# A change to a kernel

A Trainium2 kernel in raw Bass. Each change is traced through the code before it is run; then its result is given, and at the end why.

## The inputs

From the reference program:

~~~python
kernel_name = 'mk_xattn_ffn_d2_seqx_r8_b74d92'
~~~

The reference program's inputs, by name, type and shape:

~~~text
x: float32 [8, 128, 128]
ctx_1024: float32 [8, 128, 128]
L0_xattn_Wq1: float32 [128, 512]
L0_xattn_Wk1: float32 [128, 512]
L0_xattn_Wv1: float32 [128, 512]
L0_xattn_Wq2: float32 [128, 512]
L0_xattn_Wk2: float32 [128, 512]
L0_xattn_Wv2: float32 [128, 512]
L0_xattn_alpha_attn: float32 []
L0_xattn_Wout: float32 [512, 128]
L0_xattn_bout: float32 [128]
L0_ffn_Wg: float32 [128, 8]
L0_ffn_We: float32 [128, 128]
L0_ffn_be: float32 [128]
L1_xattn_Wq: float32 [128, 512]
L1_xattn_Wk: float32 [128, 512]
L1_xattn_Wv: float32 [128, 512]
L1_xattn_Wo: float32 [512, 128]
L1_xattn_bo: float32 [128]
L1_ffn_router_w: float32 [8, 128]
L1_ffn_W1: float32 [8, 128, 512]
L1_ffn_b1: float32 [8, 512]
L1_ffn_W2: float32 [8, 512, 128]
L1_ffn_b2: float32 [8, 128]
~~~

## The kernel

This version passes the check below. Parts that the changes do not touch are left out, as marked.

~~~python
from contextlib import ExitStack
import concourse.bass as bass
from concourse import mybir
ALU = mybir.AluOpType
ACT = mybir.ActivationFunctionType
AX = mybir.AxisListType
F32 = mybir.dt.float32
BF16 = mybir.dt.bfloat16
I32 = mybir.dt.int32
U32 = mybir.dt.uint32
F16 = mybir.dt.float16
EPS = 1e-5
def two_layers(nc, x, ctx_1024, L0_xattn_Wq1, L0_xattn_Wk1, L0_xattn_Wv1, L0_xattn_Wq2, L0_xattn_Wk2,
               L0_xattn_Wv2, L0_xattn_alpha_attn, L0_xattn_Wout, L0_xattn_bout, L0_ffn_Wg, L0_ffn_We,
               L0_ffn_be, L1_xattn_Wq, L1_xattn_Wk, L1_xattn_Wv, L1_xattn_Wo, L1_xattn_bo,
               L1_ffn_router_w, L1_ffn_W1, L1_ffn_b1, L1_ffn_W2, L1_ffn_b2, out):
    NT, P, D = x.shape
    INNER = L0_xattn_Wq1.shape[1]
    DH = 64
    H = INNER // DH
    C = INNER // P
    E = L0_ffn_Wg.shape[1]
    FF = L1_ffn_W1.shape[2]
    FC = FF // P
    T = NT * P
    SCALE = float(DH) ** -0.5
    CAP0 = T // E
    CAP1 = -(-(T * 5) // (E * 4))
    REM = CAP1 - P
    GR = -(-(E - 1) * REM // P)
    ST = E - 1 + GR
    PER = P // REM
    FAR = 2048.0
    ROW = 2 * D
# ... lines 35 to 37 left out
    with ctx:
        def sb(name, shape, dt=F32):
            return ctx.enter_context(nc.sbuf_tensor(name, shape, dt))
        def sems(names):
            return [ctx.enter_context(nc.semaphore(n)) for n in names.split()]
        m0, m1, s_even, s_odd, t_even, t_odd, o_a, o_b = [
            ctx.enter_context(nc.psum_tensor(n, [P, 512], F32))
            for n in ("m0", "m1", "s_even", "s_odd", "t_even", "t_odd", "o_a", "o_b")]
        s_bank, t_bank = (s_even, s_odd), (t_even, t_odd)
        def chunks(bank):
            return bank[:, :].rearrange("p (c n) -> p c n", c=C)
        ident = sb("ident", [P, P])
        ones = sb("ones", [P, P], BF16)
        before = sb("before", [P, P], BF16)
# ... lines 52 to 120 left out
        pick_id = sb("pick_id", [P, NT, 2, E], F16)
        at_rank = sb("at_rank", [P, NT, CAP1], F16)
        g_idx = sb("g_idx", [P, ST], U32)
        s_idx = sb("s_idx", [P, ST], U32)
# ... lines 125 to 135 left out
        rows_dram = nc.dram_tensor("rows_dram", [T, ROW], F32, kind="Internal").ap()
# ... lines 137 to 155 left out
        def half(n, par):
            return 2 * n - 1 + par
        def both(n):
            return 2 * n
# ... lines 160 to 170 left out
        pick_id_s, at_rank_s, idx_mm, g_idx_s, s_idx_s, rows_stored = sems(
            "pick_id_s at_rank_s idx_mm g_idx_s s_idx_s rows_stored")
# ... lines 173 to 179 left out
        def before_d1(k, c, d2_s, dl_s):
            return (dl_s, k - 1) if c else (d2_s, k)
# ... lines 182 to 185 left out
        GATHER_FOR = [[0], [7], [1], [2], [3], [4, 8], [5], [6]]
        GATHERS = [j for js in GATHER_FOR for j in js]
        ROWS_OF = {1: [0], 2: [1], 3: [2], 4: [3, 7], 5: [4], 6: [5], 7: [6, 8]}
        ROWS = [j for e in range(1, E) for j in ROWS_OF[e]]
        def rows_used(j):
            return (E - 1 - PER) * REM if j == E else P
        def experts_of(j):
            e0 = PER * (j - (E - 1))
            return slice(e0, min(e0 + PER, E - 1))
        @block.sync
        def _(sp):
# ... lines 197 to 219 left out
            def next_tile(n):
                sp.wait_ge(n_xn, n)
                sp.wait_ge(xb_s, n)
                sp.dma_start(x_in[:, :], x[bass.ds(n, 1)].rearrange("a p d -> (a p) d")).then_inc(x_in_s, 16)
                sp.wait_ge(n_mm, n)
                sp.dma_start(ctx_in[:, :], ctx_1024[bass.ds(n, 1)].rearrange("a p d -> (a p) d")).then_inc(ctx_in_s, 16)
                sp.dma_start(w1[:, bass.ds(n, 1), :].rearrange("p a f -> p (a f)"),
                             w1_d[:, bass.ds(n, 1), :].rearrange("p a f -> p (a f)")).then_inc(w1_in, 16)
                sp.dma_start(w2[:, bass.ds(n, 1), :, :].rearrange("p a c n -> p (a c) n"),
                             w2_d[:, bass.ds(n, 1), :, :].rearrange("p a c n -> p (a c) n")).then_inc(w2_in, 16)
# ... lines 230 to 250 left out
        def _(pool):
# ... lines 252 to 254 left out
            nc.gpsimd.memset(eps_col[:, :], EPS).then_inc(const_s, 1)
            pool.wait_ge(const_s, 4)
            nc.gpsimd.affine_select(out=ident[:, :], in_=ident[:, :], compare_op=ALU.not_equal, fill=1.0, base=0,
                                    pattern=[[-1, P]], channel_multiplier=1).then_inc(const_s, 1)
            def rstd(mv, r, mv_s, r_s, n):
                pool.wait_ge(mv_s, both(n))
                nc.gpsimd.tensor_tensor(r[:, 0:1], mv[:, 1:2], eps_col[:, :], ALU.add).then_inc(r_s, 1)
                pool.wait_ge(r_s, both(n) - 1)
                nc.gpsimd.tensor_tensor(r[:, 1:2], r[:, 0:1], minus_half[:, :], ALU.pow).then_inc(r_s, 1)
            def residual(k):
                pool.wait_ge(x_in_s, 16 * (k + 1))
                nc.gpsimd.tensor_tensor(xb[:, :], x_in[:, :], bout_b[:, :], ALU.add).then_inc(xb_s, 1)
            rstd(mv_n, rstd_n, n_mv, n_rstd, 1)
            pool.dma_start(alpha[:, 0:1], L0_xattn_alpha_attn.rearrange("(a b) -> a b", a=1).broadcast_to([P, 1])).then_inc(alpha_in, 16)
            nc.gpsimd.affine_select(out=before[:, :], in_=ones[:, :], compare_op=ALU.is_gt, fill=0.0, base=0,
                                    pattern=[[1, P]], channel_multiplier=-1).then_inc(const_s, 1)
            nc.gpsimd.memset(pick_sum[:, :], 0.0).then_inc(const_s, 1)
            for e in range(E):
                nc.gpsimd.memset(first_first[:, e:e + 1], float(E - e)).then_inc(const_s, 1)
            pool.wait_ge(bout_in, 16)
            residual(0)
            def count_choice(n):
                pool.wait_ge(loc_mm, n)
                nc.gpsimd.tensor_tensor(pick_sum[:, :], pick_sum[:, :], pick[:, :], ALU.add).then_inc(pick_sum_s, 1)
            def x2_and_bias(n, c):
                pool.wait_ge(x2_s, n)
                if c:
                    pool.wait_ge(x3_s, n - 1)
                nc.gpsimd.tensor_tensor(xb2[:, :], x2[:, :], bo_b[:, :], ALU.add).then_inc(xb2_s, 1)
            def move_vl(n, c):
                pool.wait_ge(vl_sb, n)
                if c:
                    pool.wait_ge(ob_mm, n - 1)
                nc.gpsimd.tensor_tensor(pool_carrier[:, :], eps_col[:, :], eps_col[:, :], ALU.add)
                nc.gpsimd.tensor_copy(vl[:, :, :], vl_next[:, :, :]).then_inc(vl_moved, 1)
            def step(k, b, c, nxt):
# ... lines 291 to 300 left out
                if b:
                    x2_and_bias(nB, c)
                if c:
                    pool.wait_ge(x3_s, nC)
                    nc.gpsimd.tensor_copy(rows_all[:, bass.ds(k - 2, 1), D:2 * D].rearrange("p a d -> p (a d)"),
                                          x3[:, :]).then_inc(x3_all_s, 1)
                    pool.wait_ge(c_h, nC)
                    nc.gpsimd.tensor_copy(rows_all[:, bass.ds(k - 2, 1), 0:D].rearrange("p a d -> p (a d)"),
                                          h_c[:, :]).then_inc(h_all_s, 1)
                    pool.wait_ge(ct_sb, nC)
                    nc.gpsimd.tensor_copy(ht_all[:, bass.ts(k - 2, P)], h_ct[:, :]).then_inc(ht_all_s, 1)
                rstd(mv_b, rstd_b, b_mv, b_rstd, nA)
                if nxt:
                    pool.wait_ge(x1_s, nA)
                    residual(k + 1)
            step(0, False, False, True)
            nc.gpsimd.iota(token[:, 0, :], [[P, NT]], base=0, channel_multiplier=1,
                           allow_small_or_imprecise_dtypes=True).then_inc(const_s, 1)
            nc.gpsimd.iota(token[:, 1, :], [[P, NT]], base=-int(FAR), channel_multiplier=1,
                           allow_small_or_imprecise_dtypes=True).then_inc(const_s, 1)
            nc.gpsimd.iota(ranks_of[:, :], [[1, CAP1]], base=0, channel_multiplier=0,
                           allow_small_or_imprecise_dtypes=True).then_inc(const_s, 1)
            nc.gpsimd.memset(minus_one[:, :], -1.0)
            nc.gpsimd.memset(pick_id[:, :, :, :], 0.0).then_inc(const_s, 1)
            pool.wait_ge(stage_b_in, 96)
            step(1, True, False, True)
            with pool.Fori(2, NT - 1) as k:
                step(k, True, True, True)
            step(NT - 1, True, True, False)
            rstd(mv_2, rstd_2, b2_mv, b2_rstd, NT)
            pool.wait_ge(b2_rstd, both(NT))
            nc.gpsimd.tensor_tensor(minus_r2[:, :], rstd_2[:, 1:2], minus_one[:, :], ALU.mult).then_inc(b2_rstd, 1)
            rstd(mv_c, rstd_c, c_mv, c_rstd, NT - 1)
            move_vl(NT, True)
            x2_and_bias(NT, True)
            pool.wait_ge(w2_in, 16 * (NT + 1))
            pool.wait_ge(x3_all_s, NT - 2)
            for t in range(4):
                nc.gpsimd.tensor_tensor(b20_x[:, t, :], rows_all[:, t, D:2 * D], b20_b[:, :], ALU.add).then_inc(b20_x_s, 1)
            rstd(mv_c, rstd_c, c_mv, c_rstd, NT)
            pool.wait_ge(x3_s, NT)
            for t in range(4, NT):
                nc.gpsimd.tensor_tensor(b20_x[:, t, :], rows_all[:, t, D:2 * D], b20_b[:, :], ALU.add).then_inc(b20_x_s, 1)
            pool.wait_ge(rows_stored, 16 * NT)
            pool.wait_ge(g_idx_s, 1)
            for j in GATHERS:
                nc.gpsimd.indirect_dma_start(
                    out=xg[:, j, :], out_offset=None,
                    in_=rows_dram, in_offset=bass.IndirectOffsetOnAxis(ap=g_idx[:, j:j + 1], axis=0),
                    bounds_check=T - 1, oob_is_err=False).then_inc(xg_in[j], 16)
            pool.wait_ge(acc_out, 32)
            pool.wait_ge(s_idx_s, 1)
            for i, j in enumerate(ROWS):
                w = rows_used(j)
                pool.wait_ge(yr_sb, i + 1)
                nc.gpsimd.indirect_dma_start(
                    out=out.rearrange("t p d -> (t p) d"),
                    out_offset=bass.IndirectOffsetOnAxis(ap=s_idx[0:w, j:j + 1], axis=0),
                    in_=y_rows[0:w, j, :], in_offset=None, bounds_check=T - 1, oob_is_err=False).then_inc(out_s, 16)
            pool.wait_ge(out_s, 16 * ST)
        @block.scalar
        def _(act):
            act.dma_start(ctx_in[:, :], ctx_1024[0]).then_inc(ctx_in_s, 16)
            act.dma_start(bout_b[:, :], L0_xattn_bout.rearrange("(a d) -> a d", a=1).broadcast_to([P, D])).then_inc(bout_in, 16)
            act.dma_start(rw_rows[:, :], L1_ffn_router_w).then_inc(small_in, 16)
            act.dma_start(b1_rows[:, :], L1_ffn_b1.rearrange("e (c p) -> (e c) p", p=P)).then_inc(small_in, 16)
            act.dma_start(b2_rows[:, :], L1_ffn_b2).then_inc(small_in, 16)
            def out_of_psum(dst, src, mm, done, n):
                act.wait_ge(mm, n)
                nc.scalar.copy(dst, src).then_inc(done, 1)
            def queries(dst, src, mm, done, n):
                act.wait_ge(mm, n)
                nc.scalar.activation(dst, src, ACT.Copy, scale=-SCALE).then_inc(done, 1)
            def exp_half(par, low_s, tmm_before, n_before, done, n, by=-1.0):
                act.wait_ge(low_s, half(n, par))
                if not (isinstance(n_before, int) and n_before == 0):
                    act.wait_ge(tmm_before, half(n_before, par))
                for c in range(C):
                    last = nc.scalar.activation(probs[:, par, c, :], chunks(s_bank[par])[:, c, :], ACT.Exp,
                                                bias=low[:, par, c:c + 1], scale=by, accum_out=wsum[:, par, c:c + 1])
                last.then_inc(done, 1)
            def turned(par, tmm, tsb, n):
                act.wait_ge(tmm, half(n, par))
                nc.scalar.copy(probs_t[:, par, :, :], chunks(t_bank[par])).then_inc(tsb[par], 1)
            def by_head(bank):
                return bank[:, :].rearrange("p (h d) -> p h d", h=H)
            def gate_exp(n):
                act.wait_ge(g_less, n)
                nc.scalar.activation(lg[:, 1, :], lg[:, 0, :], ACT.Exp, accum_out=gate[:, 1:2]).then_inc(g_exp, 1)
            def step(k, b, c, nxt):
                nA, nB, nC = k + 1, k, k - 1
                if c:
                    turned(0, dl_tmm, dl_tsb, nC)
                if b:
                    out_of_psum(h_bt[:, :], o_b[:, 0:P], bt_mm, bt_sb, nB)
                if b:
                    queries(q1[:, :, :], chunks(m1), q1_mm, q1_sb, nA)
                    out_of_psum(v1[:, :, :], by_head(m0), v1_mm, v1_sb, nA)
                exp_half(0, d1_low, *before_d1(k, c, d2_tmm, dl_tmm), d1_exp, nA)
                exp_half(1, d1_low, *before_d1(k, c, d2_tmm, dl_tmm), d1_exp, nA)
                if b:
                    gate_exp(nB)
                    act.wait_ge(vl_moved, nB)
                out_of_psum(vl_next[:, :, :], by_head(m0), vl_mm, vl_sb, nA)
                if c:
                    out_of_psum(att_bt[:, :, :], chunks(o_b), ob_mm, ob_sb, nC)
                exp_half(0, d2_low, d1_tmm, nA, d2_exp, nA)
                turned(0, d1_tmm, d1_tsb, nA)
                if b:
                    out_of_psum(h_2t[:, :], o_b[:, 3 * P:4 * P], b2t_mm, b2t_sb, nB)
                turned(1, d1_tmm, d1_tsb, nA)
                exp_half(1, d2_low, d1_tmm, nA, d2_exp, nA)
                if b:
                    queries(ql[:, :, :], chunks(m0), ql_mm, ql_sb, nB)
                if c:
                    out_of_psum(h_ct[:, :], o_b[:, 0:P], ct_mm, ct_sb, nC)
                turned(0, d2_tmm, d2_tsb, nA)
                turned(1, d2_tmm, d2_tsb, nA)
                if c:
                    out_of_psum(lg_all[:, bass.ds(k - 2, 1), :].rearrange("p a e -> p (a e)"), o_b[:, P:P + E], cl_mm, cl_s, nC)
                if b:
                    exp_half(0, dl_low, d2_tmm, nA, dl_exp, nB)
                out_of_psum(att_at[:, :, :], chunks(o_a), oa_mm, oa_sb, nA)
                if b:
                    exp_half(1, dl_low, d2_tmm, nA, dl_exp, nB)
            queries(q2[:, :, :], chunks(m0), q2_mm, q2_sb, 1)
            act.wait_ge(alpha_in, 16)
            nc.scalar.activation(alpha[:, 1:2], alpha[:, 0:1], ACT.Exp, scale=-1.0).then_inc(alpha_exp, 1)
            step(0, False, False, True)
            step(1, True, False, True)
            with act.Fori(2, NT - 1) as k:
                step(k, True, True, True)
            step(NT - 1, True, True, False)
            def hidden0(u):
                c, t0, t1, bank = HID0[u]
                w = (t1 - t0) * P
                at = c * P if bank is m1 and t0 == NT - 1 else 0
                act.wait_ge(hid0_mm, u + 1 if t0 < NT - 1 else len(HID0))
                nc.scalar.activation(hid0[:, c, t0 * P:t1 * P], bank[:, at:at + w], ACT.Relu,
                                     bias=b1_t[:, c:c + 1]).then_inc(hid0_sb, 1)
            def token_exp(r, t0, t1):
                act.wait_ge(f_less, r)
                nc.scalar.activation(r_exp[:, t0:t1, :], r_less[:, t0:t1, :], ACT.Exp).then_inc(f_exp, 1)
# ... lines 444 to 451 left out
            out_of_psum(prob_row[:, 4 * P:G0 * P], s_odd[:, 0:(G0 - 4) * P], row_mm, row_sb, 2)
            out_of_psum(att_bt[:, :, :], chunks(o_b), ob_mm, ob_sb, NT - 1)
            out_of_psum(h_2t[:, :], t_even[:, 0:P], b2t_mm, b2t_sb, NT)
            hidden0(2)
            for c in range(0, C, 2):
                act.wait_ge(ql_mm, NT)
                nc.scalar.activation(ql[:, c:c + 2, :], chunks(m0)[:, c:c + 2, :], ACT.Copy, scale=-SCALE).then_inc(ql_sb, 1)
            exp_half(0, dl_low, dl_tmm, NT - 1, dl_exp, NT, minus_r2[:, :])
            exp_half(1, dl_low, dl_tmm, NT - 1, dl_exp, NT, minus_r2[:, :])
# ... lines 461 to 465 left out
            hidden0(4)
            out_of_psum(att_bt[:, :, :], chunks(o_b), ob_mm, ob_sb, NT)
            out_of_psum(prob_row[:, G0 * P:(NT - 1) * P], m1[:, 0:P], row_mm, row_sb, 3)
            hidden0(5)
# ... lines 470 to 477 left out
            def gathered(g):
                act.wait_ge(xgt_mm, g + 1)
                for i, j in enumerate(GATHER_FOR[g]):
                    src = t_odd[:, i * P:i * P + rows_used(j)]
                    if j < E - 1:
                        last = nc.scalar.copy(xg_t[:, j, 0:P], src)
                    else:
                        last = nc.scalar.copy(xg_t[:, experts_of(j), P:CAP1], src.rearrange("p (e r) -> p e r", r=REM))
                last.then_inc(xgt_sb, 1)
            def hidden(e):
                act.wait_ge(hid_mm, 2 * (e - 1) + 1)
                for c in range(2):
                    last = nc.scalar.activation(hid[:, e % 2, c, :], (m0, s_even)[e % 2][:, c * CAP1:(c + 1) * CAP1],
                                                ACT.Relu, bias=b1_t[:, e * FC + c:e * FC + c + 1])
                last.then_inc(hid_sb_act, 1)
            def expert_out(e):
                act.wait_ge(yt_mm, e)
                nc.scalar.activation(y_t[:, e - 1, :], t_even[:, 0:P], ACT.Identity, bias=b2_t[:, e:e + 1])
                nc.scalar.activation(y_last[:, e - 1, :], t_even[:, P:CAP1], ACT.Identity,
                                     bias=b2_t[:, e:e + 1]).then_inc(yt_sb, 1)
            gathered(0)
# ... lines 499 to 506 left out
        def _(dve):
            V = nc.vector
            def stats(src, stat, mv, mv_s, n):
                V.bn_stats(stat[:, :], src).then_inc(mv_s, 1)
                dve.wait_ge(mv_s, both(n) - 1)
                V.tensor_copy(carrier[:, :], stat[:, 0:1])
                V.bn_aggr(mv[:, :], stat[:, :]).then_inc(mv_s, 1)
            def normed(dst, src, mv, r, r_s, done, n):
                dve.wait_ge(r_s, both(n))
                V.tensor_scalar(dst, src, mv[:, 0:1], r[:, 1:2], ALU.subtract, ALU.mult).then_inc(done, 1)
            def copy(dst, src, mm, done, n):
                dve.wait_ge(mm, n)
                V.tensor_copy(dst, src).then_inc(done, 1)
            def lowest_half(par, mm, low_s, exp_before, n_before, n):
                dve.wait_ge(mm, n)
                if not (isinstance(n_before, int) and n_before == 0):
                    dve.wait_ge(exp_before, half(n_before, par))
                V.tensor_reduce(low[:, par, :], chunks(s_bank[par]), AX.X, ALU.min).then_inc(low_s, 1)
            def lowest(mm, low_s, exp_before, n_before, n):
                for par in range(2):
                    lowest_half(par, mm, low_s, exp_before, n_before, n)
            def divide(par, exp_s, rec, done, n, by):
                dve.wait_ge(exp_s, half(n, par))
                V.reciprocal(rsum[:, par, :], wsum[:, par, :]).then_inc(rec, 1)
                dve.wait_ge(rec, half(n, par))
                V.scalar_tensor_tensor(out=probs[:, par, :, :], in0=probs[:, par, :, :], scalar=by,
                                       in1=rsum[:, par, :].unsqueeze(2).broadcast_to([P, C, P]),
                                       op0=ALU.mult, op1=ALU.mult).then_inc(done, 1)
# ... lines 535 to 539 left out
            dve.wait_ge(alpha_exp, 1)
            V.tensor_scalar(alpha[:, 1:2], alpha[:, 1:2], 1.0, None, ALU.add).then_inc(alpha_s, 1)
            dve.wait_ge(alpha_s, 1)
            V.reciprocal(alpha[:, 2:3], alpha[:, 1:2]).then_inc(alpha_s, 1)
            dve.wait_ge(alpha_s, 2)
            V.tensor_scalar(alpha[:, 3:4], alpha[:, 2:3], -1.0, 1.0, ALU.mult, ALU.add).then_inc(alpha_s, 1)
            dve.wait_ge(rw_mm, 1)
            V.tensor_copy(rw_t[:, :], o_a[:, 0:E]).then_inc(small_s, 1)
            V.tensor_copy(b1_t[:, :], o_a[:, 64:64 + E * FC]).then_inc(small_s, 1)
            V.tensor_copy(b2_t[:, :], o_a[:, 128:128 + E]).then_inc(small_s, 1)
            def turned_odd(tmm, tsb, n):
                dve.wait_ge(tmm, both(n))
                V.tensor_copy(probs_t[:, 1, :, :], chunks(t_odd)).then_inc(tsb[1], 1)
            def by_head(bank):
                return bank[:, :].rearrange("p (h d) -> p h d", h=H)
            def centred(dst, src, mv, mv_s, done, n):
                dve.wait_ge(mv_s, both(n))
                V.tensor_scalar(dst, src, mv[:, 0:1], None, ALU.subtract).then_inc(done, 1)
            def gate_choice(n, y):
                dve.wait_ge(y_mm, n)
# ... lines 560 to 563 left out
                V.scalar_tensor_tensor(out=ybe[:, :], in0=y[:, 0:D], scalar=rstd_b[:, 1:2], in1=be_b[:, :],
                                       op0=ALU.mult, op1=ALU.add).then_inc(y_s, 1)
                dve.wait_ge(g_less, n)
                V.scalar_tensor_tensor(out=lg[:, 2, :], in0=lg[:, 0, :], scalar=0.0, in1=first_first[:, :],
# ... lines 568 to 571 left out
                dve.wait_ge(pick_sum_s, n - 1)
                V.tensor_scalar(pick[:, :], lg[:, 2, :], gate[:, 3:4], None, ALU.is_equal).then_inc(g_pick, 1)
            def gate_result(n, earlier):
                dve.wait_ge(g_exp, n)
# ... lines 576 to 585 left out
                V.scalar_tensor_tensor(out=x2[:, :], in0=ybe[:, :], scalar=gate[:, 5:6], in1=x1[:, :],
                                       op0=ALU.mult, op1=ALU.add).then_inc(x2_s, 1)
                dve.wait_ge(x2_s, n)
                stats(x2[:, :], stat_2, mv_2, b2_mv, n)
            def per_tile(w, t0, t1):
                return w[:, t0:t1].unsqueeze(2).broadcast_to([P, t1 - t0, E])
            def per_expert(w, t0, t1):
                return w[:, :].unsqueeze(1).broadcast_to([P, t1 - t0, E])
            chain = [0]
            def done(ins, meanwhile=None, t=None):
                chain[0] += 1
                ins.then_inc(f_dve, 1)
                if t is not None:
                    meanwhile(t)
                dve.wait_ge(f_dve, chain[0])
            def prob_less(t0, t1):
                dve.wait_ge(cl_s, t1)
                done(V.tensor_reduce(r_max[:, t0:t1], lg_all[:, t0:t1, :], AX.X, ALU.max))
                V.tensor_tensor(r_less[:, t0:t1, :], lg_all[:, t0:t1, :], per_tile(r_max, t0, t1), ALU.subtract).then_inc(f_less, 1)
            def step(k, b, c, nxt):
# ... lines 606 to 614 left out
                if not b:
                    dve.wait_ge(q1_mm, nA)
                    V.tensor_scalar(q1[:, :, :], chunks(m1), -SCALE, None, ALU.mult).then_inc(q1_sb, 1)
                    copy(v1[:, :, :], by_head(m0), v1_mm, v1_sb, nA)
                copy(k2[:, :, :], chunks(m1), k2_mm, k2_sb, nA)
# ... lines 620 to 631 left out
                if c:
                    dve.wait_ge(x3_mm, nC)
                    dve.wait_ge(xb2_s, nC)
                    V.tensor_tensor(x3[:, :], m0[:, 0:D], xb2[:, :], ALU.add).then_inc(x3_s, 1)
                    dve.wait_ge(x3_s, nC)
                    stats(x3[:, :], stat_c, mv_c, c_mv, nC)
# ... lines 638 to 650 left out
                if nxt:
                    dve.wait_ge(q2_mm, k + 2)
                    V.tensor_scalar(q2[:, :, :], chunks(m0), -SCALE, None, ALU.mult).then_inc(q2_sb, 1)
                if not nxt:
                    prob_less(0, G0)
# ... lines 656 to 662 left out
                dve.wait_ge(xb_s, nA)
                V.tensor_tensor(x1[:, :], m0[:, 0:D], xb[:, :], ALU.add).then_inc(x1_s, 1)
                dve.wait_ge(x1_s, nA)
                stats(x1[:, :], stat_b, mv_b, b_mv, nA)
# ... lines 667 to 670 left out
            dve.wait_ge(const_s, 7 + E)
            step(0, False, False, True)
            dve.wait_ge(stage_b_in, 96)
            step(1, True, False, True)
            with dve.Fori(2, NT - 1) as k:
                step(k, True, True, True)
            step(NT - 1, True, True, False)
            def prob_sum(r, t0, t1):
                dve.wait_ge(f_exp, r)
                done(V.tensor_reduce(r_sum[:, t0:t1], r_exp[:, t0:t1, :], AX.X, ALU.add))
                V.reciprocal(r_prob[:, t0:t1], r_sum[:, t0:t1]).then_inc(f_prob, 1)
            def choice_marks(r, t0, t1):
                dve.wait_ge(f_less, r)
                done(V.tensor_scalar(r_tmp[:, t0:t1, :], r_less[:, t0:t1, :], 0.0, None, ALU.is_ge))
                done(V.tensor_tensor(r_mark[:, t0:t1, :], r_tmp[:, t0:t1, :], per_expert(first_first, t0, t1), ALU.mult))
            def choice_picks(t0, t1):
                done(V.tensor_reduce(r_first[:, t0:t1], r_mark[:, t0:t1, :], AX.X, ALU.max))
                V.tensor_tensor(r_pick[:, t0:t1, :], r_mark[:, t0:t1, :], per_tile(r_first, t0, t1), ALU.is_equal).then_inc(f_pick, 1)
            def choices(r, t0, t1):
                choice_marks(r, t0, t1)
                choice_picks(t0, t1)
            def pick_ids(r, t0, t1):
                dve.wait_ge(f_pick, r)
                for w in range(2):
                    V.tensor_tensor(pick_id[:, t0:t1, w, 0:E - 1], r_pick[:, t0:t1, 1:E],
                                    token[:, w, t0:t1].unsqueeze(2).broadcast_to([P, t1 - t0, E - 1]),
                                    ALU.mult).then_inc(pick_id_s, 1)
            def before_earlier(t):
                w = (t + 1) * P
                V.tensor_scalar(ahead[:, t, 0:w], prob_row[:, 0:w], r_prob[:, t:t + 1], None, ALU.is_lt)
            def before_later(t):
                if t < G0 - 1:
                    w = (t + 1) * P
                    V.tensor_scalar(ahead[:, t, w:G0 * P], prob_row[:, w:G0 * P], r_prob[:, t:t + 1], None, ALU.is_le)
            def later_row(t):
                V.tensor_tensor(ahead[:, 0:t, t * P:(t + 1) * P], prob_row[:, t * P:(t + 1) * P].unsqueeze(1).broadcast_to([P, t, P]),
                                r_prob[:, 0:t].unsqueeze(2).broadcast_to([P, t, P]), ALU.is_le).then_inc(ahead_s, 1)
            def tied(t):
                V.scalar_tensor_tensor(out=ties[:, t, :], in0=prob_row[:, t * P:(t + 1) * P], scalar=r_prob[:, t:t + 1],
                                       in1=before[:, :], op0=ALU.is_equal, op1=ALU.mult).then_inc(ahead_s, 1)
            def ranks_before(t):
                before_earlier(t)
                before_later(t)
                tied(t)
# ... lines 715 to 726 left out
            for par in range(2):
                dve.wait_ge(dl_mm, NT)
                V.tensor_reduce(low_last[:, par, :], chunks(s_bank[par]), AX.X, ALU.min).then_inc(low_last_s, 1)
                dve.wait_ge(low_last_s, par + 1)
                V.tensor_scalar(low[:, par, :], low_last[:, par, :], rstd_2[:, 1:2], None, ALU.mult).then_inc(dl_low, 1)
            dve.wait_ge(x3_mm, NT - 1)
            dve.wait_ge(xb2_s, NT - 1)
            V.tensor_tensor(rows_all[:, NT - 2, D:2 * D], o_a[:, 0:D], xb2[:, :], ALU.add).then_inc(x3_s, 1)
            dve.wait_ge(x3_s, NT - 1)
            stats(rows_all[:, NT - 2, D:2 * D], stat_c, mv_c, c_mv, NT - 1)
# ... lines 737 to 743 left out
            dve.wait_ge(cl_mm, NT - 1)
            done(V.tensor_reduce(r_max[:, G0:NT - 1], m1[:, 0:E], AX.X, ALU.max))
            V.tensor_scalar(r_less[:, G0, :], m1[:, 0:E], r_max[:, G0:NT - 1], None, ALU.subtract).then_inc(f_less, 1)
            choice_marks(2, G0, NT - 1)
            prob_sum(2, G0, NT - 1)
            choice_picks(G0, NT - 1)
            before_later(4)
            tied(4)
            ranks_before(5)
            dve.wait_ge(row_sb, 3)
            dve.wait_ge(f_prob, 2)
            before_earlier(G0)
            dve.wait_ge(x3_mm, NT)
            dve.wait_ge(xb2_s, NT)
            V.tensor_tensor(rows_all[:, NT - 1, D:2 * D], m0[:, 0:D], xb2[:, :], ALU.add).then_inc(x3_s, 1)
            dve.wait_ge(x3_s, NT)
            stats(rows_all[:, NT - 1, D:2 * D], stat_c, mv_c, c_mv, NT)
            centred(h_c[:, :], rows_all[:, NT - 1, D:2 * D], mv_c, c_mv, c_h, NT)
            tied(G0)
            later_row(G0)
            dve.wait_ge(cl_mm, NT)
            done(V.tensor_reduce(r_max[:, NT - 1:NT], t_odd[:, 0:E], AX.X, ALU.max))
            dve.wait_ge(c_rstd, both(NT))
            V.tensor_scalar(r_less[:, NT - 1, :], t_odd[:, 0:E], r_max[:, NT - 1:NT], rstd_c[:, 1:2], ALU.subtract,
                            ALU.mult).then_inc(f_less, 1)
            normed(rows_all[:, NT - 1, 0:D], rows_all[:, NT - 1, D:2 * D], mv_c, rstd_c, c_rstd, h_all_s, NT)
            prob_sum(3, NT - 1, NT)
            choice_marks(3, NT - 1, NT)
            choice_picks(NT - 1, NT)
            dve.wait_ge(f_prob, 3)
            V.tensor_scalar(ahead[:, NT - 1, 0:T - P], prob_row[:, 0:T - P], r_prob[:, NT - 1:NT], None, ALU.is_lt)
            dve.wait_ge(row_sb, 4)
            V.tensor_scalar(ahead[:, NT - 1, T - P:T], prob_row[:, T - P:T], r_prob[:, NT - 1:NT], None, ALU.is_lt)
            tied(NT - 1)
            later_row(NT - 1)
            pick_ids(1, 0, G0)
            pick_ids(2, G0, NT - 1)
            pick_ids(3, NT - 1, NT)
            dve.wait_ge(rank_mm, 1)
            done(V.tensor_tensor(r_tmp[:, :, :], o_a[:, 0:NT * E].rearrange("p (t e) -> p t e", t=NT),
                                 r_pick[:, :, :], ALU.mult))
            done(V.tensor_reduce(r_pos[:, :], r_tmp[:, :, :], AX.X, ALU.add))
            for t in range(NT):
                V.tensor_scalar(at_rank[:, t, :], ranks_of[:, :], r_pos[:, t:t + 1], None, ALU.is_equal).then_inc(at_rank_s, 1)
            dve.wait_ge(idx_mm, 1)
            V.tensor_copy(g_idx[:, :], o_b[:, 0:ST]).then_inc(g_idx_s, 1)
            V.tensor_scalar(s_idx[:, :], o_b[:, ST:2 * ST], FAR, None, ALU.add).then_inc(s_idx_s, 1)
            dve.wait_ge(b20_x_s, NT)
            for g in range(2):
                dve.wait_ge(y0_mm, g + 1)
                V.tensor_tensor(acc[:, 4 * g:4 * g + 4, :], chunks((s_even, m1)[g]), b20_x[:, 4 * g:4 * g + 4, :],
                                ALU.add).then_inc(acc_s, 1)
            def hidden(e):
                dve.wait_ge(hid_mm, 2 * (e - 1) + 2)
                for c in range(2):
                    last = V.tensor_scalar(hid[:, e % 2, 2 + c, :], (m1, s_odd)[e % 2][:, c * CAP1:(c + 1) * CAP1],
                                           b1_t[:, e * FC + 2 + c:e * FC + 3 + c], 0.0, ALU.add, ALU.max)
                last.then_inc(hid_sb_dve, 1)
            def rows_out(e):
                for j in ROWS_OF[e]:
                    i, w = ROWS.index(j), rows_used(j)
                    dve.wait_ge(yr_mm, i + 1)
                    bank = m0 if j == E - 2 else o_b if j == E else (o_a, o_b)[i % 2]
                    V.tensor_tensor(y_rows[0:w, j, :], bank[0:w, 0:D], xg[0:w, j, D:2 * D], ALU.add).then_inc(yr_sb, 1)
            for e in range(1, E):
                hidden(e)
                if e > 2:
                    rows_out(e - 2)
                if e == E - 2:
                    dve.wait_ge(b27_in, 16)
                    for j, r0 in ((E - 2, 0), (E, (E - 2 - PER) * REM)):
                        dve.wait_ge(xg_in[j], 16)
                        w = rows_used(j)
                        V.tensor_tensor(xg[r0:w, j, D:2 * D], xg[r0:w, j, D:2 * D], b27_b[r0:w, :],
                                        ALU.add).then_inc(b27_x_s, 1)
            rows_out(E - 2)
            dve.wait_ge(b27_x_s, 2)
            rows_out(E - 1)
        @block.tensor
        def _(pe):
            mm = nc.tensor.matmul
            turn = nc.tensor.transpose
            xn_t, c_t = xc_t[:, 0, :], xc_t[:, 1, :]
            def project(bank, w, src, done):
                for c in range(C):
                    last = mm(chunks(bank)[:, c, :], w[:, c * P:(c + 1) * P], src, start=True, stop=True)
                last.then_inc(done, 1)
            def project_rows(bank, w, src, done):
                mm(bank[:, :], src, w[:, :], start=True, stop=True).then_inc(done, 1)
            def scores(q, kk, done):
                for c in range(C):
                    for par in range(2):
                        rows = slice(par * DH, (par + 1) * DH)
                        last = mm(chunks(s_bank[par])[:, c, :], q[rows, c, :], kk[rows, c, :], start=True, stop=True)
                last.then_inc(done, 1)
            def turn_half(par, w, done, n):
                pe.wait_ge(w, half(n, par))
                for c in range(C):
                    last = turn(chunks(t_bank[par])[:, c, :], probs[:, par, c, :], ident[:, :])
                last.then_inc(done, 1)
            def turn_probs(w, copied_before, n_before, done, n):
                for par in range(2):
                    if copied_before is not None:
                        pe.wait_ge(copied_before[par], n_before)
                    turn_half(par, w, done, n)
            def weigh(bank, v, copied, n, fresh, done):
                for par in range(2):
                    pe.wait_ge(copied[par], n)
                for c in range(C):
                    for par in range(2):
                        last = mm(chunks(bank)[par * DH:(par + 1) * DH, c, :], v[:, 2 * c + par, :], probs_t[:, par, c, :],
                                  start=(fresh and c == 0), stop=(done is not None), skip_group_check=True)
                if done is not None:
                    last.then_inc(done, 1)
            def both_copied(tsb, n):
                pe.wait_ge(tsb[0], n)
                pe.wait_ge(tsb[1], n)
            def join_heads(bank, att_t, w, done):
                for c in range(C):
                    last = mm(bank[:, 0:D], att_t[:, c, :], w[:, c, :], start=(c == 0), stop=(c == C - 1))
                last.then_inc(done, 1)
            def turn_next(n):
                pe.wait_ge(ctx_in_s, 16 * n)
                turn(chunks(t_odd)[:, 1, :], ctx_in[:, :], ident[:, :])
                pe.wait_ge(n_xn, n)
                turn(chunks(t_odd)[:, 0, :], xn[:, :], ident[:, :]).then_inc(n_mm, 1)
            def keep_awake(bank, times):
                for _ in range(times):
                    mm(bank[:, :], ones[:, :], ones[:, :].unsqueeze(1).broadcast_to([P, 4, P]), start=True, stop=True)
# ... lines 873 to 880 left out
            def loaded(k, at, s, n=16):
                if isinstance(k, int) and k == at:
                    pe.wait_ge(s, n)
            def step(k, b, c, nxt):
# ... lines 885 to 896 left out
                if b:
                    pe.wait_ge(b_h, nB)
                    turn(o_b[:, 0:P], h_b[:, :], ident[:, :]).then_inc(bt_mm, 1)
                    pe.wait_ge(x1_s, nB)
                loaded(k, 0, wv1_in)
                project_rows(m0, wv1, xn_t, v1_mm)
                if b:
                    loaded(k, 1, stage_b_in, 96)
                    pe.wait_ge(bt_sb, nB)
                    mm(o_b[:, P:P + D + E], h_bt[:, :], we_wg[:, :], start=True, stop=True).then_inc(y_mm, 1)
                loaded(k, 0, wk2_in)
                pe.wait_ge(q1_sb, nA)
# ... lines 909 to 913 left out
                pe.wait_ge(v1_sb, nA)
                project_rows(m0, wv, c_t, vl_mm)
                if b:
                    if not c:
                        pe.wait_ge(const_s, 7)
                    count_choices(nB)
                if c:
                    pe.wait_ge(y_s, nB)
                    pe.wait_ge(vl_moved, nC)
                    weigh(o_b, vl, dl_tsb, nC, True, ob_mm)
                pe.wait_ge(k2_sb, nA)
                pe.wait_ge(d1_exp, both(nA))
# ... lines 926 to 933 left out
                if c:
                    pe.wait_ge(ob_sb, nC)
                    pe.wait_ge(vl_sb, nA)
                    join_heads(m0, att_bt, wo, x3_mm)
                    pe.wait_ge(dl_tsb[1], nC)
                elif b:
                    pe.wait_ge(d2_tsb[1], nB)
                turn_half(1, d1_w, d1_tmm, nA)
                if b:
                    pe.wait_ge(b2_h, nB)
                    turn(o_b[:, 3 * P:4 * P], h_2[:, :], ident[:, :]).then_inc(b2t_mm, 1)
                loaded(k, 0, late_a_in, 32)
                pe.wait_ge(v2_sb, nA)
# ... lines 947 to 967 left out
                if c:
                    pe.wait_ge(c_h, nC)
                    turn(o_b[:, 0:P], h_c[:, :], ident[:, :]).then_inc(ct_mm, 1)
                turn_half(0, d2_w, d2_tmm, nA)
                if nxt:
                    pe.wait_ge(n_sb, k + 2)
                turn_half(1, d2_w, d2_tmm, nA)
                if c:
                    pe.wait_ge(ct_sb, nC)
                    mm(o_b[:, P:P + E], h_ct[:, :], rw_t[:, :], start=True, stop=True).then_inc(cl_mm, 1)
                if nxt:
                    if not b:
# ... lines 980 to 991 left out
            def first_projections():
                pe.wait_ge(n_sb, 1)
                pe.wait_ge(wq2_in, 16)
                project(m0, wq2, c_t, q2_mm)
                pe.wait_ge(wk1_in, 16)
                project(m1, wk1, xn_t, k1_mm)
            def count_choices(n, out=o_a[:, 0:E]):
                pe.wait_ge(g_pick, n)
                mm(out, before[:, :], pick[:, :], start=True, stop=False)
                pe.wait_ge(pick_sum_s, n - 1)
                mm(out, ones[:, :], pick_sum[:, :], start=False, stop=True).then_inc(loc_mm, 1)
            keep_awake(s_even, 3)
            first_projections()
# ... lines 1005 to 1007 left out
            turn(o_a[:, 128:128 + E], b2_rows[:, :], ident[0:E, 0:E]).then_inc(rw_mm, 1)
            step(0, False, False, True)
            step(1, True, False, True)
            with pe.Fori(2, NT - 1) as k:
                step(k, True, True, True)
            step(NT - 1, True, True, False)
            def hidden0(u):
                c, t0, t1, bank = HID0[u]
                w = (t1 - t0) * P
                at = c * P if bank is m1 and t0 == NT - 1 else 0
                mm(bank[:, at:at + w], w1[:, 0, c * P:(c + 1) * P], ht_all[:, t0 * P:t1 * P],
                   start=True, stop=True).then_inc(hid0_mm, 1)
            def probability_row(bank, t0, t1):
                for t in range(t0, t1):
                    last = turn(chunks(bank)[:, t - t0, :], r_prob[:, t:t + 1].broadcast_to([P, P]), ident[:, :])
                last.then_inc(row_mm, 1)
            def ranks(t, n, start=False, stop=False):
                return mm(o_a[:, n * E:(n + 1) * E], ahead[:, t, n * P:(n + 1) * P], r_pick[:, t, :],
                          start=start, stop=stop, skip_group_check=True)
            def tied(t, stop=False):
                return mm(o_a[:, t * E:(t + 1) * E], ties[:, t, :], r_pick[:, t, :],
                          start=False, stop=stop, skip_group_check=True)
            def out0(t, bank, done=None, chunks_of=range(FC)):
                for c in chunks_of:
                    last = mm(chunks(bank)[:, t % 4, :], hid0[:, c, t * P:(t + 1) * P], w2[:, 0, c, :],
                              start=(c == 0), stop=(c == FC - 1))
                if done is not None:
                    last.then_inc(done, 1)
            def ranks_of_tile(t):
                pe.wait_ge(ahead_s, t + 1)
                for n in range(G0):
                    ranks(t, n, start=(t == 0 and n == 0))
                tied(t)
            def ranks_of_later(t):
                pe.wait_ge(ahead_s, G0 + 2 * (t - G0) + 1)
                for n in range(t + 1):
                    ranks(t, n)
                tied(t)
                pe.wait_ge(ahead_s, G0 + 2 * (t - G0) + 2)
                for n in range(t):
                    last = ranks(n, t, stop=(t == NT - 1 and n == t - 1))
                return last
# ... lines 1050 to 1071 left out
            pe.wait_ge(vl_moved, NT - 1)
            weigh(o_b, vl, dl_tsb, NT - 1, True, ob_mm)
            pe.wait_ge(row_sb, 2)
            hidden0(2)
# ... lines 1076 to 1078 left out
            pe.wait_ge(x1_s, NT)
            project(m0, wq, h_2t[:, :], ql_mm)
            pe.wait_ge(ob_sb, NT - 1)
            pe.wait_ge(g_kept, NT)
# ... lines 1083 to 1097 left out
            ranks_of_tile(2)
            keep_awake(m0, 4)
            turn_half(0, dl_w, dl_tmm, NT)
            pe.wait_ge(c_h, NT - 1)
            turn(m1[:, P:2 * P], rows_all[:, NT - 2, 0:D], ident[:, :]).then_inc(ct_mm, 1)
            keep_awake(m0, 3)
            turn_half(1, dl_w, dl_tmm, NT)
            pe.wait_ge(ct_sb, NT - 1)
            mm(m1[:, 0:E], ht_all[:, (NT - 2) * P:(NT - 1) * P], rw_t[:, :], start=True, stop=True).then_inc(cl_mm, 1)
            hidden0(4)
            pe.wait_ge(vl_moved, NT)
            pe.wait_ge(hid0_sb, 4)
            weigh(o_b, vl, dl_tsb, NT, True, ob_mm)
            pe.wait_ge(f_prob, 2)
            probability_row(m1, G0, NT - 1)
            pe.wait_ge(dl_exp, both(NT))
            hidden0(5)
            pe.wait_ge(ob_sb, NT)
            pe.wait_ge(hid0_sb, 5)
            join_heads(m0, att_bt, wo, x3_mm)
            hidden0(6)
            pe.wait_ge(row_sb, 3)
            hidden0(7)
            ranks_of_tile(3)
            both_copied(dl_tsb, NT)
            pe.wait_ge(c_h, NT)
            turn(t_even[:, 0:P], h_c[:, :], ident[:, :]).then_inc(ct_mm, 1)
            ranks_of_tile(4)
            ranks_of_tile(5)
            pe.wait_ge(ct_sb, NT)
            mm(t_odd[:, 0:E], h_ct[:, :], rw_t[:, :], start=True, stop=True).then_inc(cl_mm, 1)
            pe.wait_ge(w2_in, 16 * (NT + 1))
            pe.wait_ge(hid0_sb, 8)
            out0(0, s_even)
            pe.wait_ge(h_all_s, NT - 1)
            turn(t_even[:, 0:P], rows_all[:, NT - 1, 0:D], ident[:, :]).then_inc(ct_mm, 1)
            out0(1, s_even, chunks_of=range(2))
            pe.wait_ge(f_prob, 3)
            pe.wait_ge(ct_sb, NT + 1)
            probability_row(t_even, NT - 1, NT)
            for u in range(8, 12):
                hidden0(u)
            out0(1, s_even, chunks_of=range(2, FC))
            pe.wait_ge(f_pick, 2)
            ranks_of_later(G0)
            pe.wait_ge(f_pick, 3)
            ranks_of_later(NT - 1).then_inc(rank_mm, 1)
            out0(2, s_even)
            pe.wait_ge(hid0_sb, 12)
            ids = o_b[:, 0:2 * ST].rearrange("p (w j) -> p w j", w=2)
            pe.wait_ge(const_s, 11 + E)
            pe.wait_ge(pick_id_s, 6)
            for half_of in (range(0, NT // 2), range(NT // 2, NT)):
                for t in half_of:
                    pe.wait_ge(at_rank_s, t + 1)
                    mm(ids[:, :, 0:E - 1], at_rank[:, t, 0:P], pick_id[:, t, :, 0:E - 1],
                       start=(t == 0), stop=(t == NT - 1), skip_group_check=True)
                for t in half_of:
                    for k in range(PER):
                        last = mm(ids[k * REM:(k + 1) * REM, :, E - 1:ST], at_rank[:, t, P:CAP1],
                                  pick_id[:, t, :, :].rearrange("p w (g k) -> p w g k", g=GR)[:, :, :, k],
                                  start=False, stop=(t == NT - 1), skip_group_check=True)
            last.then_inc(idx_mm, 1)
            out0(3, s_even, y0_mm)
            out0(4, m1)
            out0(5, m1)
            out0(6, m1)
            pe.wait_ge(row_sb, 4)
            pe.wait_ge(f_less, 3)
            def gathered(g):
                if g:
                    pe.wait_ge(xgt_sb, g)
                for i, j in enumerate(GATHER_FOR[g]):
                    pe.wait_ge(xg_in[j], 16)
                    w = rows_used(j)
                    last = turn(t_odd[:, i * P:i * P + w], xg[0:w, j, 0:D], ident[0:w, 0:w])
                last.then_inc(xgt_mm, 1)
            def hidden_first(t0, t1):
                for g in range(2):
                    for c in range(2):
                        f = 2 * g + c
                        last = mm((s_even, s_odd)[g][:, c * CAP1 + t0:c * CAP1 + t1], w1[:, 1, f * P:(f + 1) * P],
                                  xg_t[:, 0, t0:t1], start=True, stop=True)
                    if t1 == CAP1:
                        last.then_inc(hid_mm, 1)
            def hidden(e):
                pe.wait_ge(xgt_sb, e + 1)
                for g in range(2):
                    if e > 2:
                        pe.wait_ge((hid_sb_act, hid_sb_dve)[g], e - 2)
                    bank = ((m0, m1), (s_even, s_odd))[e % 2][g]
                    for c in range(2):
                        f = 2 * g + c
                        last = mm(bank[:, c * CAP1:(c + 1) * CAP1], w1[:, e, f * P:(f + 1) * P],
                                  xg_t[:, e - 1, :], start=True, stop=True)
                    last.then_inc(hid_mm, 1)
            def expert_out(e):
                pe.wait_ge(hid_sb_act, e)
                pe.wait_ge(hid_sb_dve, e)
                if e > 1:
                    pe.wait_ge(yt_sb, e - 1)
                for c in range(FC):
                    last = mm(t_even[:, 0:CAP1], w2[:, e, c, :], hid[:, e % 2, c, :],
                              start=(c == 0), stop=(c == FC - 1))
                last.then_inc(yt_mm, 1)
            def rows(e):
                for j in ROWS_OF[e]:
                    i, w = ROWS.index(j), rows_used(j)
                    pe.wait_ge(yt_sb, e)
                    if i >= 2:
                        pe.wait_ge(yr_sb, i - 1)
                    src = y_t[:, j, :] if j < E - 1 else y_last[:, experts_of(j), :].rearrange("p e r -> p (e r)")
                    turn((o_a, o_b)[i % 2][0:w, 0:D], src, ident[:, :]).then_inc(yr_mm, 1)
            gathered(0)
            pe.wait_ge(acc_s, 1)
            pe.wait_ge(s_idx_s, 1)
            out0(NT - 1, m1, chunks_of=range(2))
            pe.wait_ge(xgt_sb, 1)
# ... lines 1216 to 1219 left out
            pe.wait_ge(xgt_sb, 2)
            hidden_first(P, CAP1)
            gathered(2)
            keep_awake(t_even, 2)
# ... lines 1224 to 1233 left out
            def last_rows(out, t0, t1, c):
                return mm(out, hid[:, (E - 1) % 2, c, t0:t1], w2[:, E - 1, c, :], start=(c == 0), stop=(c == FC - 1))
            for c in range(FC):
                if c == 2:
                    rows(E - 2)
                last = last_rows(m0[:, 0:D], 0, P, c)
            last.then_inc(yr_mm, 1)
            others = (E - 2 - PER) * REM
            pe.wait_ge(yr_sb, ROWS.index(E) - 1)
            turn(o_b[0:others, 0:D], y_last[:, PER:E - 2, :].rearrange("p e r -> p (e r)"), ident[:, :])
            for c in range(FC):
                last = last_rows(o_b[others:others + REM, 0:D], P, CAP1, c)
            last.then_inc(yr_mm, 1)
_INS = ['x', 'ctx_1024', 'L0_xattn_Wq1', 'L0_xattn_Wk1', 'L0_xattn_Wv1', 'L0_xattn_Wq2', 'L0_xattn_Wk2', 'L0_xattn_Wv2',
# ... lines 1248 to 1250 left out
_OUTS = [((8, 128, 128), 'float32')]
def kernel(**inputs):
# ... lines 1253 to 1255 left out
    from concourse.bass_utils import run_bass_kernel_spmd as _run
    nc = _bacc.Bacc("TRN2", target_bir_lowering=False, num_devices=1)
    arrays, args = {}, []
    for name in _INS:
# ... lines 1260 to 1263 left out
        args.append(nc.dram_tensor(f"in_{name}_dram", a.shape, _mybir.dt.from_np(a.dtype), kind="ExternalInput").ap())
    for i, (shape, dtype) in enumerate(_OUTS):
        dt = _mybir.dt.from_np(_np.dtype(dtype))
        args.append(nc.dram_tensor(f"out_{i}_dram", shape, dt, kind="ExternalOutput").ap())
# ... lines 1268 to 1272 left out
~~~

## The check

Each version is built for the chip and then run in the instruction-level simulator with its race detector on. The run must end, and the outputs must be finite and agree with the reference within bounds. A version can fail by a data race, a semaphore race, a deadlock, NaN or inf, wrong values, a read of memory that it has not written, or a refusal by the build. The simulator fills memory that was never written with NaN and refuses most reads of bytes that still belong to an earlier tile.

## Change 1, to the kernel above

~~~diff
--- before.py
+++ after.py
@@ -343,7 +343,9 @@
                 nc.gpsimd.tensor_tensor(b20_x[:, t, :], rows_all[:, t, D:2 * D], b20_b[:, :], ALU.add).then_inc(b20_x_s, 1)
             pool.wait_ge(rows_stored, 16 * NT)
             pool.wait_ge(g_idx_s, 1)
-            for j in GATHERS:
+            for i, j in enumerate(GATHERS):
+                if i == 1:
+                    pool.wait_ge(g_idx_s, 2)
                 nc.gpsimd.indirect_dma_start(
                     out=xg[:, j, :], out_offset=None,
                     in_=rows_dram, in_offset=bass.IndirectOffsetOnAxis(ap=g_idx[:, j:j + 1], axis=0),
@@ -786,8 +788,11 @@
             for t in range(NT):
                 V.tensor_scalar(at_rank[:, t, :], ranks_of[:, :], r_pos[:, t:t + 1], None, ALU.is_equal).then_inc(at_rank_s, 1)
             dve.wait_ge(idx_mm, 1)
-            V.tensor_copy(g_idx[:, :], o_b[:, 0:ST]).then_inc(g_idx_s, 1)
-            V.tensor_scalar(s_idx[:, :], o_b[:, ST:2 * ST], FAR, None, ALU.add).then_inc(s_idx_s, 1)
+            V.tensor_copy(g_idx[:, 0:E - 1], o_b[:, 0:E - 1]).then_inc(g_idx_s, 1)
+            dve.wait_ge(idx_mm, 2)
+            V.tensor_copy(g_idx[:, E - 1:ST], m0[:, 0:GR]).then_inc(g_idx_s, 1)
+            V.tensor_scalar(s_idx[:, 0:E - 1], o_b[:, E - 1:2 * (E - 1)], FAR, None, ALU.add)
+            V.tensor_scalar(s_idx[:, E - 1:ST], m0[:, GR:2 * GR], FAR, None, ALU.add).then_inc(s_idx_s, 1)
             dve.wait_ge(b20_x_s, NT)
             for g in range(2):
                 dve.wait_ge(y0_mm, g + 1)
@@ -1144,19 +1149,20 @@
             ranks_of_later(NT - 1).then_inc(rank_mm, 1)
             out0(2, s_even)
             pe.wait_ge(hid0_sb, 12)
-            ids = o_b[:, 0:2 * ST].rearrange("p (w j) -> p w j", w=2)
+            ids = o_b[:, 0:2 * (E - 1)].rearrange("p (w j) -> p w j", w=2)
+            ids_rem = m0[:, 0:2 * GR].rearrange("p (w j) -> p w j", w=2)
             pe.wait_ge(const_s, 11 + E)
             pe.wait_ge(pick_id_s, 6)
-            for half_of in (range(0, NT // 2), range(NT // 2, NT)):
-                for t in half_of:
-                    pe.wait_ge(at_rank_s, t + 1)
-                    mm(ids[:, :, 0:E - 1], at_rank[:, t, 0:P], pick_id[:, t, :, 0:E - 1],
-                       start=(t == 0), stop=(t == NT - 1), skip_group_check=True)
-                for t in half_of:
-                    for k in range(PER):
-                        last = mm(ids[k * REM:(k + 1) * REM, :, E - 1:ST], at_rank[:, t, P:CAP1],
-                                  pick_id[:, t, :, :].rearrange("p w (g k) -> p w g k", g=GR)[:, :, :, k],
-                                  start=False, stop=(t == NT - 1), skip_group_check=True)
+            for t in range(NT):
+                pe.wait_ge(at_rank_s, t + 1)
+                last = mm(ids, at_rank[:, t, 0:P], pick_id[:, t, :, 0:E - 1],
+                          start=(t == 0), stop=(t == NT - 1), skip_group_check=True)
+            last.then_inc(idx_mm, 1)
+            for t in range(NT):
+                for k in range(PER):
+                    last = mm(ids_rem[k * REM:(k + 1) * REM, :, :], at_rank[:, t, P:CAP1],
+                              pick_id[:, t, :, :].rearrange("p w (g k) -> p w g k", g=GR)[:, :, :, k],
+                              start=(t == 0), stop=(t == NT - 1), skip_group_check=True)
             last.then_inc(idx_mm, 1)
             out0(3, s_even, y0_mm)
             out0(4, m1)
~~~

### Trace

1. Hunks in order.
 - Pool gather loop: `for i, j in enumerate(GATHERS)`, with `pool.wait_ge(g_idx_s, 2)` added at `i == 1`.
 - DVE: the g_idx copy splits into columns 0:E-1 from o_b and E-1:ST from m0, with `dve.wait_ge(idx_mm, 2)` between. The s_idx write splits the same way, and only its second half increments s_idx_s.
 - PE: `ids` shrinks to o_b[:, 0:2*(E-1)]. `ids_rem` is new at m0[:, 0:2*GR]. Two loops replace the half_of loops, and idx_mm is now incremented twice.

2. Constants. NT=8, P=128 and T=1024. GATHER_FOR names j from 0 to 8, so ST=9; E=8 gives CAP1=ceil(5120/32)=160, REM=32, GR=ceil(224/128)=2, ST=7+2=9 and PER=4, which agree. Thus `ids` is o_b[:, 0:14] seen as [128,2,7], and `ids_rem` is m0[:, 0:4] seen as [128,2,2].

3. Shapes of the main matmul. The output [128,2,7] meets at_rank[:, t, 0:128] as stationary (128 columns) and pick_id[:, t, :, 0:7] as moving (2x7). The layout is w*7+j, so w=0 occupies columns 0..6 and w=1 occupies 7..13. DVE reads o_b[:, 0:7] for g_idx and o_b[:, 7:14] for s_idx. The halves match.

4. Shapes of the remainder matmul. Stationary at_rank[:, t, 128:160] has 32 columns; moving pick_id[..., k] of "(g k)" is [128,2,2]; the output is partitions 32k..32k+31, 4 columns. Layout w*2+g: w=0 in columns 0..1, w=1 in 2..3. DVE reads m0[:, 0:2] into g_idx[:, 7:9] and m0[:, 2:4] into s_idx[:, 7:9]. Partition block k of j=7+g holds expert index 4g+k, which fits `experts_of(j)` starting at 4(j-7). For g=1, k=3 the column is pick_id index 7, zeroed by Pool's memset and not written by pick_ids (0:E-1). It gives 0 in both; the s_idx value is 2048, and rows_used(8)=96 excludes it anyway.

5. Do the four starts at t=0 destroy each other? Before, only the o_b matmul at t=0 had start. Now k=0 starts on partitions 0..31, k=1 on 32..63, k=2 on 64..95, k=3 on 96..127. The Trainium skill's PSUM page says the clearing covers the 2 KiB bank times the 32-partition quadrants that the matmul writes. Each k owns one quadrant exactly. At t=1, k=0 finds its bits set from t=0 and adds; at t=4 the same; at t=7 stop is set. One matmul writes both w and both g, so no second group opens in a quadrant. The sums are whole.

6. In o_b, the start at t=0 covers all 128 partitions and columns 0..13; t=1..7 add. The rest of o_b is no longer read by the index copies. Good values, and each of the 14 columns is written.

7. Is m0 free when `ids_rem` first writes? Earlier m0 work in the tail: `join_heads(m0, att_bt, wo, x3_mm)` is read by DVE into rows_all[:, NT-1, D:2*D]. DVE then raises c_h to NT through `centred`, after waiting for x3_s NT. PE executed `pe.wait_ge(c_h, NT)` before transposing h_c, well before the ids code. So that read is finished. The HID0 banks are left out; if some unit used m0, `pe.wait_ge(hid0_sb, 12)` stands in front and covers all twelve relu reads. Earlier ql reads by ACT in m0 precede the last dl work: x3 for NT depends on them. No live reader remains in the printed lines.

8. Who writes m0 next, while DVE still reads it? After the second idx_mm increment PE runs out0(3) in s_even and out0(4), (5), (6) in m1, then gathered(0) in t_odd, then `pe.wait_ge(acc_s, 1)` and `pe.wait_ge(s_idx_s, 1)`. That s_idx_s increment now sits on the instruction that reads m0[:, GR:2*GR], the last of the four. The g_idx copy from m0 is earlier on DVE, a strict FIFO. Any m0 write in the left-out lines 1216 to 1233, and hidden(2) in m0, comes later. The bank is held long enough.

9. Overlap during the split: DVE copies o_b after idx_mm 1 while PE writes m0. Those are different banks, hence no collision. PE does not return to o_b until rows(), again behind s_idx_s. DVE touches m0 only after idx_mm 2, which hangs on the last remainder matmul, and matmuls complete in program order.

10. Was a wait lost with the old half_of loops? The new first loop waits `at_rank_s, t + 1` for t=0..7, so value 8 is reached before the remainder loop reads at_rank[:, t, P:CAP1]. The waits on const_s and pick_id_s remain in front of both loops.

11. Pool. GATHERS = [0,7,1,2,3,4,8,5,6]. Trip i=0 uses j=0, column 0, written by the first copy (g_idx_s 1). Trip i=1 uses j=7, column 7, after g_idx_s 2. Trip i=6 (j=8) and the last i=8 (j=6) are later. While the first gather may still read column 0, DVE writes columns 7:9, bytes 28..35 of each partition against 0..3: disjoint.

12. The first s_idx tensor_scalar has no increment. Does Pool see its columns? Both tensor_scalars are on DVE, whose queue is strict FIFO, and the second carries the increment; neither reads the other's output. The same form appears in ranks_before, where only `tied` increments for PE's reads. Pool's scatters wait for s_idx_s 1, then also for yr_sb, which later DVE instructions raise. That closes it.

13. Semaphores and progress. idx_mm has increments 1 and 2 from PE in order; g_idx_s has 1 and 2 from DVE in order; s_idx_s still reaches 1. Between idx_mm 1 and 2 PE waits for nothing. DVE waiting for 2 therefore always ends, and Pool at g_idx_s 2 follows. No cycle.

14. Legality: DVE reads PSUM fp32 and writes SBUF u32, as before. Outputs start at partitions 0, 32, 64, 96 with M=32, legal column tiles. The partly hidden step, gate_choice, gate_result and kernel code is not needed for these accesses.

15. Weighing. The riskiest new access is the remainder accumulation in m0. Its starting clears are confined to a quadrant each, its earlier readers are closed by `pe.wait_ge(c_h, NT)` and `pe.wait_ge(hid0_sb, 12)`, and its overwrite by `pe.wait_ge(s_idx_s, 1)`. No fault was found; the forecast is that it passes.

Verdict before the run: it passes the check (chance of passing: 91 in 100).

### Result

The version passed the check.

## Why change 1 passed

A near version failed with a data race:

~~~text
PsumBankConflict: PSUM bank conflict (core 0): DVE READ(o_b) and the earlier PE WRITE(o_b) both use PSUM bank 7, partitions 0-31, and nothing orders them: the earlier instruction is PE instruction #1091 and engine DVE is only synchronized with PE instructions through #1062.
Prior Instruction I-2395 :  PE Matmult out=[dt.float32@o_b_set+7:[[512, 32], [9, 2], [1, 2]]] in=[dt.float16@pick_id_set+112:[[128, 128], [4, 4]], dt.float16@at_rank_set+1248:[[1280, 128], [1, 32]]] start_tensor_calc=False stop_tensor_calc=True tile_size=(128, 32) tile_position=(0, 0) 
[cut]
~~~

From that version to this one:

~~~diff
--- before.py
+++ after.py
@@ -791,6 +791,7 @@
             V.tensor_copy(g_idx[:, 0:E - 1], o_b[:, 0:E - 1]).then_inc(g_idx_s, 1)
             dve.wait_ge(idx_mm, 2)
-            V.tensor_copy(g_idx[:, E - 1:ST], o_b[:, E - 1:ST]).then_inc(g_idx_s, 1)
-            V.tensor_scalar(s_idx[:, :], o_b[:, ST:2 * ST], FAR, None, ALU.add).then_inc(s_idx_s, 1)
+            V.tensor_copy(g_idx[:, E - 1:ST], m0[:, 0:GR]).then_inc(g_idx_s, 1)
+            V.tensor_scalar(s_idx[:, 0:E - 1], o_b[:, E - 1:2 * (E - 1)], FAR, None, ALU.add)
+            V.tensor_scalar(s_idx[:, E - 1:ST], m0[:, GR:2 * GR], FAR, None, ALU.add).then_inc(s_idx_s, 1)
             dve.wait_ge(b20_x_s, NT)
             for g in range(2):
@@ -1149,17 +1150,18 @@
             out0(2, s_even)
             pe.wait_ge(hid0_sb, 12)
-            ids = o_b[:, 0:2 * ST].rearrange("p (w j) -> p w j", w=2)
+            ids = o_b[:, 0:2 * (E - 1)].rearrange("p (w j) -> p w j", w=2)
+            ids_rem = m0[:, 0:2 * GR].rearrange("p (w j) -> p w j", w=2)
             pe.wait_ge(const_s, 11 + E)
             pe.wait_ge(pick_id_s, 6)
             for t in range(NT):
                 pe.wait_ge(at_rank_s, t + 1)
-                last = mm(ids[:, :, 0:E - 1], at_rank[:, t, 0:P], pick_id[:, t, :, 0:E - 1],
+                last = mm(ids, at_rank[:, t, 0:P], pick_id[:, t, :, 0:E - 1],
                           start=(t == 0), stop=(t == NT - 1), skip_group_check=True)
             last.then_inc(idx_mm, 1)
             for t in range(NT):
                 for k in range(PER):
-                    last = mm(ids[k * REM:(k + 1) * REM, :, E - 1:ST], at_rank[:, t, P:CAP1],
+                    last = mm(ids_rem[k * REM:(k + 1) * REM, :, :], at_rank[:, t, P:CAP1],
                               pick_id[:, t, :, :].rearrange("p w (g k) -> p w g k", g=GR)[:, :, :, k],
-                              start=False, stop=(t == NT - 1), skip_group_check=True)
+                              start=(t == 0), stop=(t == NT - 1), skip_group_check=True)
             last.then_inc(idx_mm, 1)
             out0(3, s_even, y0_mm)
~~~

The weak point is the early release of the main indices. `dve.wait_ge(idx_mm, 1)` lets DVE read o_b while PE continues with 32 remainder matmuls. The line that keeps this right is `ids_rem = m0[:, 0:2 * GR]...`: those matmuls write another bank. DVE reads m0 only after `dve.wait_ge(idx_mm, 2)`.

The near version wrote the remainder to `ids[k * REM:(k + 1) * REM, :, E - 1:ST]` in o_b. Its message names DVE READ(o_b) against a PE write at offset 7, partitions 0-31, with DVE synchronized only through #1062. Instruction #1091 is then the 29th remainder matmul, t=7, k=0: at_rank offset 7·160+128=1248 and pick_id offset 7·16=112 agree. The DVE read is likely `g_idx[:, 0:E - 1]`, the only one between the two waits. Disjoint columns do not help. The rule, from the message and the PSUM page, is that engines must be ordered per bank and 32-partition quadrant.

The new bank needs its own starts. `start=(t == 0)` for each k clears one quadrant only. Earlier m0 data is released by `pe.wait_ge(c_h, NT)`, and DVE's m0 reads are released by `pe.wait_ge(s_idx_s, 1)`.

The trace in hindsight. The forecast was right. Step 9 decided it: o_b is read while PE writes m0, and m0 is read only after idx_mm 2. Steps 5, 7 and 8 close the accumulation and both lifetimes of m0. Step 7 leans on HID0, whose banks are left out, and closes it with `pe.wait_ge(hid0_sb, 12)`; steps 8 and 9 lean on left-out PE lines that follow `pe.wait_ge(s_idx_s, 1)`. The simulator's pass settles these doubts for the checker; behaviour on a chip is not run.

To carry over. When one PSUM result is split so that a reader starts on the first part while matmuls still write the second, check that the parts lie in different banks or different 32-partition quadrants, not just different columns. Then check the new bank's start flags per quadrant, its last earlier reader and its next writer.
